# Masked gated cross-attention with layer norms and a quantised gated FFN

A Trainium2 kernel in Tile, and a series of changes to it. Each change is traced through the code, then its result is given.

The kernel ranks the 32 batches by the number of trailing keys they need, and at run time takes `short_attention` if every batch needs at least one key and fits its entry in `CAPS`, else `general_attention`. `short_attention` lists events with times for eight groups of four batches, sorts them and calls them in that order; PE does projections, scores, transposes and attention sums in PSUM, while Activation and DVE evacuate, and with Pool normalise and quantise, and SP moves data. Weight rows are quantised and transposed into `wgT`, `wuT` and `wdT` between the attention events. After the branch the FFN multiplies the quantised integer values, held in BF16, and adds the stored residual. Tile orders all accesses by the dependences it tracks and gives each tag its slots at first write.

## The inputs

The reference program's inputs, by name, type and shape:

~~~text
x: float32 [32, 100, 512]
ctx_1024: float32 [32, 722, 512]
mask_BxS2_bk1: bool [32, 722]
g_xattn: float32 [1]
g_ffn: float32 [1]
L0_xattn_W: float32 [512, 512]
L0_xattn_final_v: float32 [1, 512]
L0_ffn_clip_x: float32 [1]
L0_ffn_clip_down: float32 [1]
L0_ffn_w_gate: float32 [1408, 512]
L0_ffn_w_up: float32 [1408, 512]
L0_ffn_w_down: float32 [512, 1408]
~~~

## The kernel

This version passes the check below.

~~~python
import math
from contextlib import ExitStack
from functools import partial
import concourse.bass as bass
import concourse.tile as tile
from concourse import mybir
from concourse.masks import make_identity
from concourse._compat import with_exitstack
F32 = mybir.dt.float32
F32R = mybir.dt.float32r
BF16 = mybir.dt.bfloat16
I32 = mybir.dt.int32
U8 = mybir.dt.uint8
AF = mybir.ActivationFunctionType
ALU = mybir.AluOpType
AX = mybir.AxisListType
PSUM = bass.MemoryType.PSUM
P = 128
B, S, D = 32, 100, 512
S2 = 722
NL = 4
FF = 1408
NFC = D // P
NIC = FF // P
GB = 4
NG = B // GB
NP = B // 2
TB = GB * S
NT = B * S
NTT = NT // P
LN_EPS = 1e-5
QMAX = 127.0
MAGIC = 12582912.0
MASKED = -1e30
def _plan():
    order = [r for g in range(NG) for r in (g, B // 2 - 1 - g, B // 2 + g, B - 1 - g)]
    caps = []
    for r in order:
        u = (B - r) / (B + 1)
        c = S2 // 4 * (u + 0.75 * math.sqrt(u * (1.0 - u) / (B + 2))) + 1.0
        caps.append(min(S2 // 4, 2 * math.ceil(c / 2)))
    return order, caps
ORDER, CAPS = _plan()
NKG = [sum(CAPS[g * GB : (g + 1) * GB]) for g in range(NG)]
KMAX = max(CAPS)
NX = 16
def first_key(i):
    return sum(CAPS[i // GB * GB : i])
class Common:
    def __init__(self, nc, **kw):
        self.nc = nc
        self.__dict__.update(kw)
    def ln_stats(self, pool, src, mv, b):
        nc = self.nc
        st = pool.tile([S, nc.vector.BN_STATS_DIM], F32, tag="bnst", name=f"bnst{b}")
        nc.vector.bn_stats(st, src)
        nc.vector.bn_aggr(mv[:, b, :], st)
    def ln_rstd(self, mv, rstd, b0, n):
        nc, sl = self.nc, slice(b0, b0 + n)
        nc.gpsimd.tensor_scalar(rstd[:, sl], mv[:, sl, 1], LN_EPS, 1.0, ALU.add, ALU.mult)
        nc.gpsimd.tensor_tensor(rstd[:, sl], rstd[:, sl], self.nhalf[:, :n], ALU.pow)
    def ln_apply(self, dst, src, mv, rstd, b):
        self.nc.vector.tensor_scalar(dst, src, mv[:, b, 0:1], rstd[:, b : b + 1], ALU.subtract, ALU.mult)
    def weight_tile(self, pool, ps, src, row0, width, scale_col, dst):
        nc = self.nc
        pieces = [(c, min(D, width - c)) for c in range(0, width, D)]
        name = f"{dst.name}_{row0}"
        ws, wqs, inv = {}, {}, {}
        def load(k):
            c, n = pieces[k]
            ws[k] = pool.tile([P, n], F32, tag="wnat", bufs=4, name=f"wn_{name}_{c}")
            nc.sync.dma_start(out=ws[k], in_=src[row0 : row0 + P, c : c + n])
        def scale():
            big = pool.tile([P, len(pieces)], F32, tag="wbig", name=f"wb_{name}")
            for k in range(len(pieces)):
                nc.vector.tensor_reduce(big[:, k : k + 1], ws[k], AX.X, ALU.max, apply_absolute_value=True)
            if len(pieces) > 1:
                nc.vector.tensor_reduce(big[:, 0:1], big, AX.X, ALU.max)
            nc.vector.tensor_scalar_mul(scale_col, big[:, 0:1], 1.0 / QMAX)
            inv[0] = pool.tile([P, 1], F32, tag="winv", name=f"wi_{name}")
            nc.vector.reciprocal(inv[0], scale_col)
        def quantise(k):
            c, n = pieces[k]
            w = ws.pop(k)
            wqs[k] = pool.tile([P, n], BF16, tag="wq", bufs=4, name=f"wq_{name}_{c}")
            nc.gpsimd.tensor_scalar(w, w, inv[0], MAGIC, ALU.mult, ALU.add)
            nc.gpsimd.tensor_scalar(wqs[k], w, -MAGIC, 1.0, ALU.add, ALU.mult)
        def transpose(k):
            c0, m = pieces[k][0] // P, pieces[k][1] // P
            wq = wqs.pop(k)
            tp = ps.tile([P, m, P], BF16, tag="misc", name=f"wtp_{name}_{c0}")
            for c in range(m):
                nc.tensor.transpose(tp[:, c, :], wq[:, c * P : (c + 1) * P], self.identb)
            nc.scalar.copy(dst[:, c0 : c0 + m, row0 : row0 + P], tp)
        return load, scale, [(partial(quantise, k), partial(transpose, k)) for k in range(len(pieces))]
    def x2_prep(self, pool, ps, xn, i):
        nc = self.nc
        tp = ps.tile([P, NFC, S], F32, tag="misc", name=f"x2tp{i}")
        for c in range(NFC):
            nc.tensor.transpose(tp[:, c, :], xn[:, c * P : (c + 1) * P], self.ident[:S, :S])
        t = pool.tile([P, NFC * S], F32, tag="xs2", name=f"xs2_{i}")
        tp = tp.rearrange("p c s -> p (c s)")
        nc.scalar.copy(t, tp)
        nc.vector.tensor_reduce(self.amax[:, i : i + 1], tp, AX.X, ALU.max, apply_absolute_value=True)
        return lambda: nc.sync.dma_start(out=self.xn2_dram[bass.ds(self.batch(i), 1)].rearrange("o p n -> p (o n)"), in_=t)
    def weight_work(self):
        c = self
        work = [(c.w_gate, i * P, D, c.sg[:, i : i + 1], c.wgT) for i in range(NIC)]
        work += [(c.w_up, i * P, D, c.su[:, i : i + 1], c.wuT) for i in range(NIC)]
        work += [(c.w_down, i * P, FF, c.sd[:, i : i + 1], c.wdT) for i in range(NFC)]
        return work
def general_attention(tc, cm):
    nc = tc.nc
    KC = (S2 + P - 1) // P
    KLAST = S2 - (KC - 1) * P
    NFULL = (KC - 1) * P
    HALVES = ((0, 362), (362, 360))
    with ExitStack() as es:
        p2 = es.enter_context(tc.tile_pool(name="gp2", bufs=2))
        ps_k = es.enter_context(tc.tile_pool(name="gps_k", bufs=2, space=PSUM))
        ps_1 = es.enter_context(tc.tile_pool(name="gps_1", bufs=1, space=PSUM))
        wT = p2.tile([P, NFC, D], F32, name="wT", bufs=1)
        nc.sync.dma_start(out=wT, in_=cm.w_t.rearrange("(c p) h -> p c h", p=P))
        ctxT, vnat, msk, qT, kT, prob, pv, sums = ({} for _ in range(8))
        xr = cm.xr
        def load_x(g):
            for i in range(g * GB, (g + 1) * GB):
                cm.load_x(i)
        def load_ctx(b):
            v = cm.batch(b)
            c = p2.tile([P, S2 * NFC], F32, tag="ctxT", name=f"gctxT{b}")
            nc.sync.dma_start(out=c, in_=cm.ctx_t[bass.ds(v, 1)].rearrange("o p n -> p (o n)"))
            m = p2.tile([S, S2], U8, tag="mask", name=f"gmask{b}")
            nc.sync.dma_start(out=m, in_=cm.mask[bass.ds(v, 1), :].to_broadcast([S, S2]))
            t = p2.tile([P, KC, D], F32, tag="vnat", name=f"gvnat{b}")
            nc.sync.dma_start(out=t[:, : KC - 1, :],
                              in_=cm.ctx_nat[bass.ds(v, 1), :NFULL, :].rearrange("o (c p) d -> p (o c) d", p=P))
            nc.sync.dma_start(out=t[:KLAST, KC - 1, :],
                              in_=cm.ctx_nat[bass.ds(v, 1), NFULL:, :].rearrange("o p d -> p (o d)"))
            ctxT[b], msk[b], vnat[b] = c.rearrange("p (k c e) -> p k c e", c=NFC, e=2), m, t
        def ln1(g):
            for j in range(GB):
                cm.ln_stats(p2, xr[g * GB + j], cm.mv1, g * GB + j)
            cm.ln_rstd(cm.mv1, cm.rstd1, g * GB, GB)
        def ln2(g):
            cm.ln_rstd(cm.mv2, cm.rstd2, g * GB, GB)
            for j in range(GB):
                b = g * GB + j
                cm.ln_apply(xr[b], xr[b], cm.mv2, cm.rstd2, b)
                cm.x2_prep(p2, ps_1, xr[b], b)()
        def q_pair(pr):
            xnT = p2.tile([P, NFC, 2 * S], F32, tag="xnT", name=f"gxnT{pr}", bufs=1)
            for j in range(2):
                b = 2 * pr + j
                xn = p2.tile([S, D], F32, tag="xn", name=f"gxn{b}")
                cm.ln_apply(xn, xr[b], cm.mv1, cm.rstd1, b)
                tp = ps_1.tile([P, NFC, S], F32, tag="misc", name=f"gxtp{b}")
                for c in range(NFC):
                    nc.tensor.transpose(tp[:, c, :], xn[:, c * P : (c + 1) * P], cm.ident[:S, :S])
                nc.scalar.copy(xnT[:, :, j * S : (j + 1) * S], tp)
            q = p2.tile([P, NL, 2 * S], F32, tag="qT", name=f"gqT{pr}")
            for lp in range(NL // 2):
                qp = ps_1.tile([P, 2, 2 * S], F32, tag="misc", name=f"gqp{pr}_{lp}")
                for k in range(2):
                    l = 2 * lp + k
                    for c in range(NFC):
                        nc.tensor.matmul(qp[:, k, :], wT[:, c, l * P : (l + 1) * P], xnT[:, c, :],
                                         start=(c == 0), stop=(c == NFC - 1))
                for k in range(2):
                    l = 2 * lp + k
                    nc.vector.tensor_scalar(q[:, l, :], qp[:, k, :], 0.0, cm.fv[:, l : l + 1], ALU.max, ALU.mult)
            qT[pr] = q
        def k_proj(b, l):
            k = p2.tile([P, S2], F32, tag="kT", name=f"gkT{b}_{l}", bufs=3)
            for k0, n in HALVES:
                kp = ps_k.tile([P, n], F32, tag="kp", name=f"gkp{b}_{l}_{k0}")
                for c in range(NFC):
                    nc.tensor.matmul(kp, wT[:, c, l * P : (l + 1) * P],
                                     ctxT[b][:, k0 // 2 : (k0 + n) // 2, c, :],
                                     start=(c == 0), stop=(c == NFC - 1))
                if k0 == 0:
                    nc.scalar.activation(k[:, :n], kp, AF.Relu)
                else:
                    nc.vector.tensor_scalar_max(k[:, k0:], kp, 0.0)
            kT[b, l] = k
        def scores(b, l):
            k, pr = kT.pop((b, l)), b // 2
            sp = ps_1.tile([S, 2, 512], F32, tag="sc", name=f"gsc{b}_{l}")
            e = p2.tile([S, S2], F32, tag="prob", name=f"gprob{b}_{l}", bufs=3)
            for a, (k0, n) in enumerate(HALVES):
                nc.tensor.matmul(sp[:, a, :n], qT[pr][:, l, (b % 2) * S : (b % 2 + 1) * S], k[:, k0 : k0 + n],
                                 start=True, stop=True)
            for a, (k0, n) in enumerate(HALVES):
                nc.vector.scalar_tensor_tensor(e[:, k0 : k0 + n], msk[b][:, k0 : k0 + n], MASKED, sp[:, a, :n],
                                               ALU.mult, ALU.add)
            nmax = p2.tile([S, 1], F32, tag="nmax", name=f"gnmax{b}_{l}")
            nc.vector.tensor_reduce(nmax, e, AX.X, ALU.max, negate=True)
            if l == 0:
                sums[b] = p2.tile([S, NL], F32, tag="sums", name=f"gsums{b}")
            nc.scalar.activation(e, e, AF.Exp, bias=nmax, accum_out=sums[b][:, l : l + 1])
            prob[b, l] = e
        def prob_t(b, l):
            e = prob.pop((b, l))
            tp = ps_1.tile([P, 2, 512], F32, tag="pT", name=f"gpT{b}_{l}")
            eT = p2.tile([P, KC, S], F32, tag="eT", name=f"geT{b}_{l}")
            for c in range(KC - 1):
                nc.tensor.transpose(tp[:, 0, c * S : (c + 1) * S], e[:, c * P : (c + 1) * P], cm.ident[:S, :S])
            nc.tensor.transpose(tp[:KLAST, 1, :S], e[:, (KC - 1) * P :], cm.ident[:S, :S])
            nc.vector.tensor_copy(eT[:, : KC - 1, :].rearrange("p c s -> p (c s)"), tp[:, 0, : (KC - 1) * S])
            nc.scalar.copy(eT[:KLAST, KC - 1, :], tp[:KLAST, 1, :S])
            return eT
        def attend(b, l, eT):
            if l == 0:
                pv[b] = ps_1.tile([S, D], F32, tag="pv", name=f"gpv{b}")
            cols = slice(l * P, (l + 1) * P)
            for c in range(KC):
                kc = P if c < KC - 1 else KLAST
                nc.tensor.matmul(pv[b][:, cols], eT[:kc, c, :], vnat[b][:kc, c, cols],
                                 start=(c == 0), stop=(c == KC - 1))
            if l == NL - 1:
                r = p2.tile([S, NL], F32, tag="r", name=f"gr{b}")
                nc.vector.reciprocal(r, sums.pop(b))
                nc.vector.tensor_scalar_mul(r, r, cm.tanh_x[:S])
                for ll in range(NL):
                    cols = slice(ll * P, (ll + 1) * P)
                    nc.vector.scalar_tensor_tensor(xr[b][:, cols], pv[b][:, cols], r[:, ll : ll + 1], xr[b][:, cols],
                                                   ALU.mult, ALU.add)
                nc.sync.dma_start(out=cm.x2_dram[bass.ds(cm.batch(b), 1)].rearrange("o s d -> s (o d)"), in_=xr[b])
                cm.ln_stats(p2, xr[b], cm.mv2, b)
        weights = cm.weight_work()
        load_ctx(0)
        load_x(1)
        load_ctx(1)
        ln1(0)
        ln1(1)
        steps = [(b, l) for b in range(B) for l in range(NL)]
        n = len(steps)
        for i in range(n + 2):
            if i < n:
                b, l = steps[i]
                k_proj(b, l)
                if i == 0:
                    q_pair(0)
            eT = prob_t(*steps[i - 2]) if i >= 2 else None
            if 1 <= i <= n:
                scores(*steps[i - 1])
            if i >= 2:
                pb, pl = steps[i - 2]
                attend(pb, pl, eT)
                if pl == NL - 1:
                    if pb + 2 < B:
                        load_ctx(pb + 2)
                    if pb % GB == GB - 1:
                        g = pb // GB
                        ln2(g)
                        if g + 2 < NG:
                            load_x(g + 2)
                            ln1(g + 2)
            if i < n:
                if b % 2 == 1 and l == 1 and b // 2 + 1 < B // 2:
                    q_pair(b // 2 + 1)
                elif weights and b >= 2:
                    load, scale, parts = cm.weight_tile(p2, ps_1, *weights.pop(0))
                    for k in range(len(parts)):
                        load(k)
                    scale()
                    for part in parts:
                        for step in part:
                            step()
        assert not weights
def short_attention(tc, cm):
    nc = tc.nc
    with ExitStack() as es:
        p2 = es.enter_context(tc.tile_pool(name="w2", bufs=2))
        ps = es.enter_context(tc.tile_pool(name="wps", bufs=2, space=PSUM))
        nmask = p2.tile([B, KMAX], BF16, name="nmask", bufs=1)
        cH, cL, xn1, xT, qT, kT, val, prob, xn2, store, bias = ({} for _ in range(11))
        xr = cm.xr
        def load_ctx(g):
            for i in range(g * GB, (g + 1) * GB):
                cm.load_ctx(i)
        def load_v(i):
            v, val[i] = cm.batch(i), []
            for c in range(chunks(i)):
                t = p2.tile([P, D], F32, tag="v", name=f"v{i}_{c}", bufs=11)
                k0 = S2 - (chunks(i) - c) * P
                nc.sync.dma_start(out=t, in_=cm.ctx_nat[bass.ds(v, 1), k0 : k0 + P, :].rearrange("o p d -> p (o d)"))
                val[i].append(t)
        def chunks(i):
            return (CAPS[i] + P - 1) // P
        def split_ctx(g, each=False):
            cH[g] = p2.tile([P, NFC, NKG[g]], F32R, tag="cH", name=f"cH{g}", bufs=1)
            cL[g] = p2.tile([P, NFC, NKG[g]], F32R, tag="cL", name=f"cL{g}", bufs=1)
            pieces = [(first_key(i), CAPS[i]) for i in range(g * GB, (g + 1) * GB)] if each else [(0, NKG[g])]
            for k0, n in pieces:
                r = cm.raw[:, k0 * NFC : (k0 + n) * NFC].rearrange("p (k c e) -> p c k e", c=NFC, e=2)
                H, L = (t[g][:, :, k0 : k0 + n].rearrange("p c (k e) -> p c k e", e=2) for t in (cH, cL))
                nc.scalar.copy(H, r)
                nc.vector.tensor_tensor(L, r, H.bitcast(F32), ALU.subtract)
        def normalise(dst, src, mv, rstd, i):
            nb = p2.tile([S, 1], F32, tag="nb", name=f"nb_{dst.name}", bufs=3)
            nc.vector.scalar_tensor_tensor(nb, mv[:, i, 0:1], -1.0, rstd[:, i : i + 1], ALU.mult, ALU.mult)
            nc.scalar.activation(dst, src, AF.Identity, bias=nb, scale=rstd[:, i : i + 1])
        def ln1(i, n):
            for k in range(i, i + n):
                cm.ln_stats(p2, xr[k], cm.mv1, k)
            cm.ln_rstd(cm.mv1, cm.rstd1, i, n)
        def x_apply(i):
            xn1[i] = p2.tile([S, D], F32, tag="xn", name=f"xn{i}")
            normalise(xn1[i], xr[i], cm.mv1, cm.rstd1, i)
        def x_prep(i):
            g, j = i // GB, i % GB
            if j == 0:
                xT[g] = tuple(p2.tile([P, NFC, TB], F32R, tag=f"xT{n}", name=f"xT{n}{g}", bufs=1) for n in "HL")
            xn = xn1.pop(i)
            tp = ps.tile([P, NFC, S], F32, tag="misc", name=f"xtp{i}")
            for c in range(NFC):
                nc.tensor.transpose(tp[:, c, :], xn[:, c * P : (c + 1) * P], cm.ident[:S, :S])
            H, L = (t[:, :, j * S : (j + 1) * S] for t in xT[g])
            nc.scalar.copy(H, tp)
            nc.vector.tensor_tensor(L, tp, H.bitcast(F32), ALU.subtract)
        def project(dst, l, H, L):
            cols = slice(l * P, (l + 1) * P)
            terms = [(w, t, c) for w, t in ((cm.wH, H), (cm.wL, H), (cm.wH, L)) for c in range(NFC)]
            for n, (w, t, c) in enumerate(terms):
                nc.tensor.matmul(dst, w[:, c, cols], t[:, c, :], start=(n == 0), stop=(n == len(terms) - 1))
        def q_proj(g, l):
            if l == 0:
                qT[g] = p2.tile([P, NL, TB], F32, tag="qT", name=f"qT{g}")
            qp = ps.tile([P, TB], F32, tag="kp", name=f"qp{g}_{l}")
            project(qp, l, *xT[g])
            nc.vector.tensor_scalar(qT[g][:, l, :], qp, 0.0, cm.fv[:, l : l + 1], ALU.max, ALU.mult)
        def k_proj(g, l):
            if l == 0:
                kT[g] = p2.tile([P, NL, NKG[g]], F32, tag="kT", name=f"kT{g}")
            kp = ps.tile([P, NKG[g]], F32, tag="kp", name=f"kp{g}_{l}")
            project(kp, l, cH[g], cL[g])
            nc.scalar.activation(kT[g][:, l, :], kp, AF.Relu)
        units = [(i, h0, NL // chunks(i)) for i in range(B) for h0 in range(0, NL, NL // chunks(i))]
        of_group = [[n for n, u in enumerate(units) if u[0] // GB == g] for g in range(NG)]
        def scores(n):
            i, h0, nh = units[n]
            g, j, c = i // GB, i % GB, CAPS[i]
            w, k0 = chunks(i) * P, first_key(i)
            sp = ps.tile([S, nh, w], F32, tag="sc", name=f"sc{n}")
            nc.tensor.matmul(sp[:, :, :c], cm.pick[:, i : i + 1].to_broadcast([B, S]),
                             nmask[:, KMAX - c :].rearrange("b (o k) -> b o k", o=1).to_broadcast([B, nh, c]),
                             start=True, stop=False)
            for h in range(nh):
                nc.tensor.matmul(sp[:, h, :c], qT[g][:, h0 + h, j * S : (j + 1) * S], kT[g][:, h0 + h, k0 : k0 + c],
                                 start=False, stop=(h == nh - 1))
            e = p2.tile([S, nh, w], F32, tag="e", name=f"e{n}", bufs=3)
            if c < w:
                nc.gpsimd.memset(e[:, :, : w - c], 0.0)
            nmax = p2.tile([S, nh], F32, tag="nmax", name=f"nmax{n}")
            nc.vector.tensor_reduce(nmax, sp[:, :, :c], AX.X, ALU.max, negate=True)
            sums = p2.tile([S, nh], F32, tag="sums", name=f"sums{n}", bufs=3)
            for h in range(nh):
                nc.scalar.activation(e[:, h, w - c :], sp[:, h, :c], AF.Exp, bias=nmax[:, h : h + 1],
                                     accum_out=sums[:, h : h + 1])
            prob[n] = e, sums
        def prob_t(n):
            e, sums = prob[n]
            e = e.rearrange("s h k -> s (h k)")
            tp = ps.tile([P, 4, S], F32, tag="pT", name=f"pT{n}", bufs=1)
            for c in range(4):
                nc.tensor.transpose(tp[:, c, :], e[:, c * P : (c + 1) * P], cm.ident[:S, :S])
            eT = p2.tile([P, 4, S], F32, tag="eT", name=f"eT{n}")
            nc.scalar.copy(eT, tp)
            r = p2.tile([S, units[n][2], 1], F32, tag="r", name=f"r{n}")
            nc.vector.reciprocal(r[:, :, 0], sums)
            nc.vector.tensor_scalar_mul(r, r, cm.tanh_x[:S])
            prob[n] = eT, r
        def attend(n):
            i, h0, nh = units[n]
            eT, r = prob.pop(n)
            m = chunks(i)
            pv = ps.tile([S, nh, P], F32, tag="pv", name=f"pv{n}", bufs=1)
            for h in range(nh):
                cols = slice((h0 + h) * P, (h0 + h + 1) * P)
                for c in range(m):
                    nc.tensor.matmul(pv[:, h, :], eT[:, h * m + c, :], val[i][c][:, cols],
                                     start=(c == 0), stop=(c == m - 1))
            t = p2.tile([S, nh, P], F32, tag="av", name=f"av{n}")
            nc.vector.tensor_tensor(t, pv, r.to_broadcast([S, nh, P]), ALU.mult)
            xs = xr[i][:, h0 * P : (h0 + nh) * P]
            nc.gpsimd.tensor_tensor(xs, xs, t.rearrange("s h d -> s (h d)"), ALU.add)
        def ln2(i):
            cm.ln_stats(p2, xr[i], cm.mv2, i)
            cm.ln_rstd(cm.mv2, cm.rstd2, i, 1)
        def x2_apply(i):
            xn2[i] = p2.tile([S, D], F32, tag="xn2", name=f"xn2_{i}")
            normalise(xn2[i], xr[i], cm.mv2, cm.rstd2, i)
        def x2_prep(i):
            store[i] = cm.x2_prep(p2, ps, xn2.pop(i), i)
        def store_x2(i):
            nc.sync.dma_start(out=cm.x2_dram[bass.ds(cm.batch(i), 1)].rearrange("o s d -> s (o d)"), in_=xr[i])
        def store_xn2(i):
            store.pop(i)()
        ev = []
        def at(time, fn, *a):
            ev.append((time, len(ev), fn, a))
        nc.vector.tensor_scalar_mul(nmask, cm.mrow[:, S2 - KMAX :], MASKED)
        at(-2.0, split_ctx, 0, True)
        for g in range(NG):
            t0 = 8.0 * g
            for l in range(NL):
                at(t0 + (4.5 if g == 0 else 0.5) + l, q_proj, g, l)
                at(t0 + (0.5 if g == 0 else 4.5) + l, k_proj, g, l)
            for j in range(GB):
                i = g * GB + j
                at(t0 + 3.2 + 1.6 * j, load_v, i)
                if g > 0:
                    at(t0 - 11.8 + 2 * j, cm.load_x, i)
                if j % 2 == 0:
                    at(t0 - 6.0 + 1.5 * j, ln1, i, 2)
                at(t0 - 5.0 + j, x_apply, i)
                at(t0 - 3.9 + j, x_prep, i)
            if g > 0:
                at(t0 + 0.1, split_ctx, g)
                at(t0 - 6.0, load_ctx, g)
            nu = len(of_group[g])
            for k, n in enumerate(of_group[g]):
                t = t0 + 8.05 + 8.0 * k / nu
                at(t, scores, n)
                at(t + 1.4, prob_t, n)
                at(t + 2.4, attend, n)
                if k + 1 == nu or units[of_group[g][k + 1]][0] != units[n][0]:
                    i = units[n][0]
                    at(t + 3.3, ln2, i)
                    at(t + 4.0, x2_apply, i)
                    at(t + 4.9, x2_prep, i)
                    at(t + 4.4, store_x2, i)
                    at(t + 5.6, store_xn2, i)
        work = cm.weight_work()
        pieces = sum((w[2] + D - 1) // D for w in work)
        t = 1.0
        for w in work:
            load, scale, steps = cm.weight_tile(p2, ps, *w)
            dt = 57.0 / pieces
            for k in range(len(steps)):
                at(t + k * dt, load, k)
            last = t + (len(steps) - 1) * dt
            at(last + 1.2, scale)
            for k, (quantise, transpose) in enumerate(steps):
                at(last + 1.6 + k * dt, quantise)
                at(last + 3.4 + k * dt, transpose)
            t += len(steps) * dt
        for _, _, fn, a in sorted(ev, key=lambda e: e[:2]):
            fn(*a)
@with_exitstack
def gated_xattn_ffn(ctx: ExitStack, tc: tile.TileContext, x, ctx_nat, ctx_t, mask, plan, g_xattn, g_ffn,
                    w_t, final_v, clip_x, clip_down, w_gate, w_up, w_down, out):
    nc = tc.nc
    const = ctx.enter_context(tc.tile_pool(name="const", bufs=1))
    dram = ctx.enter_context(tc.tile_pool(name="dram", bufs=1, space=bass.MemoryType.DRAM))
    x2_dram = dram.tile([B, S, D], F32, name="x2d", tag="x2d")
    xn2_dram = dram.tile([B, P, NFC * S], F32, name="xn2d", tag="xn2d")
    es_w = ExitStack()
    wgu = es_w.enter_context(tc.tile_pool(name="wgu", bufs=1, side="right"))
    wgT = wgu.tile([P, NFC, FF], BF16, name="wgT")
    wuT = wgu.tile([P, NFC, FF], BF16, name="wuT")
    wdT = const.tile([P, NIC, D], BF16, name="wdT")
    sg = const.tile([P, NIC], F32, name="sg")
    su = const.tile([P, NIC], F32, name="su")
    sd = const.tile([P, NFC], F32, name="sd")
    es_a = ExitStack()
    apool = es_a.enter_context(tc.tile_pool(name="att", bufs=1, side="right"))
    mrow = apool.tile([B, S2], U8, name="mrow")
    nc.sync.dma_start(out=mrow, in_=mask)
    pl = const.tile([B, 2 * B + 2], F32, name="plan")
    nc.scalar.dma_start(out=pl, in_=plan)
    place, caps, index, tie = pl[:, :B], pl[0:1, B : 2 * B], pl[:, 2 * B : 2 * B + 1], pl[:, 2 * B + 1 :]
    es_s = ExitStack()
    start = es_s.enter_context(tc.tile_pool(name="start", bufs=1))
    wT = start.tile([P, NFC, D], F32, name="wT")
    for l in range(NL):
        nc.scalar.dma_start(out=wT[:, :, l * P : (l + 1) * P],
                            in_=w_t[:, l * P : (l + 1) * P].rearrange("(c p) h -> p c h", p=P))
    back = start.tile([B, S2], F32, name="back")
    nc.gpsimd.iota(back, [[-1, S2]], base=S2, channel_multiplier=0, allow_small_or_imprecise_dtypes=True)
    ident = const.tile([P, P], F32, name="ident")
    make_identity(nc, ident)
    ones = const.tile([P, P], F32, name="ones")
    nc.vector.memset(ones, 1.0)
    keys = apool.tile([B, 1], F32, name="keys")
    nc.vector.scalar_tensor_tensor(back, mrow, 0.0, back, ALU.is_equal, ALU.mult)
    nc.vector.tensor_reduce(keys, back, AX.X, ALU.max)
    skey = apool.tile([B, 1], F32, name="skey")
    nc.vector.tensor_scalar(skey, keys, float(B), tie, ALU.mult, ALU.add)
    diag = apool.tile([B, B], F32, name="diag")
    nc.vector.tensor_scalar_mul(diag, ident[:B, :B], skey)
    perm = const.tile([1, B], I32, name="perm")
    fits = apool.tile([1, B], F32, name="fits")
    flag = apool.tile([1, 1], I32, name="flag")
    pick = apool.tile([B, B], BF16, name="pick")
    with tc.tile_pool(name="ps_0", bufs=1, space=PSUM) as ps_0:
        krow = ps_0.tile([B, B], F32, name="krow")
        nc.tensor.matmul(krow, ones[:B, :B], diag, start=True, stop=True)
        nc.vector.tensor_scalar(diag, krow, skey, None, ALU.is_gt)
        rank = apool.tile([B, 1], F32, name="rank")
        nc.vector.tensor_reduce(rank, diag, AX.X, ALU.add)
        nc.vector.tensor_scalar(diag, place, rank, None, ALU.is_equal)
        row = ps_0.tile([1, 2, B], F32, name="row")
        nc.tensor.matmul(row[:, 0, :], index, diag, start=True, stop=True)
        nc.tensor.matmul(row[:, 1, :], keys, diag, start=True, stop=True)
        nc.vector.tensor_copy(perm, row[:, 0, :])
        nc.vector.tensor_tensor(fits, row[:, 1, :], caps, ALU.is_le)
        nc.vector.scalar_tensor_tensor(fits, row[:, 1, :], 1.0, fits, ALU.is_ge, ALU.mult)
        nc.vector.tensor_reduce(flag, fits, AX.X, ALU.min)
    nc.vector.tensor_copy(pick, diag)
    regs = {}
    def batch(i):
        if i not in regs:
            regs[i] = nc.values_load(perm[0:1, i : i + 1], engines=[mybir.EngineType.SP], min_val=0, max_val=B - 1,
                                     skip_runtime_bounds_check_because="a batch's index, by its rank")
        return regs[i]
    raw_ctx = apool.tile([P, max(NKG) * NFC], F32, name="raw_ctx")
    xtiles = [apool.tile([S, D], F32, name=f"x{n}") for n in range(NX)]
    xr = {i: xtiles[i % NX] for i in range(B)}
    def load_ctx(i):
        k0, n = first_key(i) * NFC, CAPS[i] * NFC
        nc.sync.dma_start(out=raw_ctx[:, k0 : k0 + n],
                          in_=ctx_t[bass.ds(batch(i), 1), :, S2 * NFC - n :].rearrange("o p n -> p (o n)"))
    def load_x(i):
        nc.sync.dma_start(out=xr[i], in_=x[bass.ds(batch(i), 1)].rearrange("o p d -> p (o d)"))
    for i in range(GB):
        load_ctx(i)
    for i in range(GB):
        load_x(i)
    wH = apool.tile([P, NFC, D], F32R, name="wH")
    wL = apool.tile([P, NFC, D], F32R, name="wL")
    for l in range(NL):
        cols = slice(l * P, (l + 1) * P)
        nc.scalar.copy(wH[:, :, cols], wT[:, :, cols])
        nc.vector.tensor_tensor(wL[:, :, cols], wT[:, :, cols], wH[:, :, cols].bitcast(F32), ALU.subtract)
    es_s.close()
    identb = const.tile([P, P], BF16, name="identb")
    nc.vector.tensor_copy(identb, ident)
    nmagic = const.tile([P, 1], F32, name="nmagic")
    nc.gpsimd.memset(nmagic, -MAGIC)
    pmagic = const.tile([P, 1], F32, name="pmagic")
    nc.gpsimd.memset(pmagic, MAGIC)
    nhalf = const.tile([S, GB], F32, name="nhalf")
    nc.gpsimd.memset(nhalf, -0.5)
    amax = const.tile([P, B], F32, name="amax")
    raw = const.tile([P, 4], F32, name="raw")
    for j, src in enumerate((g_xattn, g_ffn, clip_x, clip_down)):
        nc.gpsimd.dma_start(out=raw[:, j : j + 1], in_=src.rearrange("(o n) -> o n", o=1).to_broadcast([P, 1]))
    act = const.tile([P, 4], F32, name="act")
    nc.scalar.activation(act[:, 2:4], raw[:, 2:4], AF.Sigmoid)
    nc.scalar.activation(act[:, 0:2], raw[:, 0:2], AF.Tanh)
    tanh_x, tanh_f, sig_x, sig_d = (act[:, j : j + 1] for j in range(4))
    fv = const.tile([P, NL], F32, name="fv")
    nc.gpsimd.dma_start(out=fv, in_=final_v)
    mv1 = apool.tile([S, B, 2], F32, name="mv1")
    rstd1 = apool.tile([S, B], F32, name="rstd1")
    mv2 = apool.tile([S, B, 2], F32, name="mv2")
    rstd2 = apool.tile([S, B], F32, name="rstd2")
    cm = Common(nc, ident=ident, identb=identb, nhalf=nhalf, amax=amax, tanh_x=tanh_x, fv=fv, xr=xr, w_t=w_t, wH=wH, wL=wL,
                mv1=mv1, rstd1=rstd1, mv2=mv2, rstd2=rstd2, x2_dram=x2_dram, xn2_dram=xn2_dram,
                w_gate=w_gate, w_up=w_up, w_down=w_down, wgT=wgT, wuT=wuT, wdT=wdT, sg=sg, su=su, sd=sd,
                batch=batch, load_x=load_x, load_ctx=load_ctx, raw=raw_ctx, ctx_nat=ctx_nat, ctx_t=ctx_t, mask=mask, mrow=mrow, pick=pick)
    ok = nc.values_load(flag[0:1, 0:1], min_val=0, max_val=1,
                        skip_runtime_bounds_check_because="the least of zeros and ones")
    first = dict(regs)
    with tc.If(ok == 1, preferred_fallthrough_block=True) as cond:
        short_attention(tc, cm)
    with cond.Else():
        regs.clear()
        regs.update(first)
        general_attention(tc, cm)
    es_a.close()
    small = ctx.enter_context(tc.tile_pool(name="small", bufs=1))
    def global_scale(pool, ps, parts, sig, name):
        mx = pool.tile([P, 1], F32, name=f"mx_{name}")
        nc.vector.tensor_reduce(mx, parts, AX.X, ALU.max)
        row = ps.tile([1, P], F32, name=f"row_{name}", tag="gs", bufs=1)
        nc.tensor.transpose(row, mx, ident)
        gm = pool.tile([1, 1], F32, name=f"gm_{name}")
        nc.vector.tensor_reduce(gm, row, AX.X, ALU.max)
        col = ps.tile([P, 1], F32, name=f"col_{name}", tag="gs", bufs=1)
        nc.tensor.matmul(col, ones[0:1, :], gm, start=True, stop=True)
        sc = pool.tile([P, 1], F32, name=f"sc_{name}")
        nc.vector.tensor_scalar(sc, col, sig, 1.0 / QMAX, ALU.mult, ALU.mult)
        inv = pool.tile([P, 1], F32, name=f"inv_{name}")
        nc.vector.reciprocal(inv, sc)
        return sc, inv
    hpool = ctx.enter_context(tc.tile_pool(name="h", bufs=1))
    h = hpool.tile([P, NIC, NT], F32, name="h")
    hmax = small.tile([P, NG * NIC], F32, name="hmax")
    with tc.tile_pool(name="ffn", bufs=2) as fp, tc.tile_pool(name="ps_f", bufs=3, space=PSUM) as ps_f:
        xs, xq = {}, {}
        def load(g):
            xs[g] = fp.tile([P, GB, NFC, S], F32, name=f"xs{g}", tag="xs")
            nc.sync.dma_start(out=xs[g], in_=xn2_dram[g * GB : (g + 1) * GB].rearrange("j p (c s) -> p j c s", c=NFC))
        def quantise_x(g, parts):
            xq[g] = fp.tile([P, GB, NFC, S], BF16, name=f"xq{g}", tag="xq")
            n = NFC // parts
            for c in range(0, NFC, n):
                t, q = xs[g][:, :, c : c + n, :], xq[g][:, :, c : c + n, :]
                nc.scalar.activation(t, t, AF.Identity, bias=pmagic, scale=sx_inv)
                nc.vector.tensor_scalar(t, t, MAGIC + QMAX, MAGIC - QMAX - 1.0, ALU.min, ALU.max)
                if parts > 1:
                    nc.vector.tensor_scalar(q, t, MAGIC, None, ALU.subtract)
                else:
                    nc.gpsimd.tensor_scalar(q, t, -MAGIC, 1.0, ALU.add, ALU.mult)
        load(0)
        load(1)
        sx, sx_inv = global_scale(small, ps_f, amax, sig_x, "x")
        sgx = small.tile([P, NIC], F32, name="sgx")
        sux = small.tile([P, NIC], F32, name="sux")
        quantise_x(0, NFC)
        nc.vector.tensor_scalar_mul(sgx, sg, sx)
        nc.vector.tensor_scalar_mul(sux, su, sx)
        for g in range(NG):
            for i in range(NIC):
                gp = ps_f.tile([P, TB], F32, name=f"gp{g}_{i}", tag="gp")
                up = ps_f.tile([P, TB], F32, name=f"up{g}_{i}", tag="up")
                for dst, w in ((gp, wgT), (up, wuT)):
                    for c in range(NFC):
                        nc.tensor.matmul(dst, w[:, c, i * P : (i + 1) * P], xq[g][:, :, c, :],
                                         start=(c == 0), stop=(c == NFC - 1))
                hs = h[:, i, g * TB : (g + 1) * TB]
                sl = fp.tile([P, TB], F32, name=f"sl{g}_{i}", tag="sl")
                nc.scalar.activation(sl, gp, AF.Silu, scale=sgx[:, i : i + 1])
                nc.vector.scalar_tensor_tensor(hs, up, sux[:, i : i + 1], sl, ALU.mult, ALU.mult)
                nc.vector.tensor_reduce(hmax[:, g * NIC + i : g * NIC + i + 1], hs, AX.X, ALU.max,
                                        apply_absolute_value=True)
                if i == 2 and g + 1 < NG:
                    quantise_x(g + 1, 1)
                if i == 4 and g + 2 < NG:
                    load(g + 2)
    es_w.close()
    with tc.tile_pool(name="o", bufs=4) as op, tc.tile_pool(name="ps_o", bufs=4, space=PSUM) as ps_o:
        sdp = ps_o.tile([P, D], F32, name="sdp", tag="sdp", bufs=1)
        for c in range(NFC):
            dg = op.tile([P, P], F32, name=f"dg{c}", tag="dg")
            nc.gpsimd.tensor_scalar(dg, ident, sd[:, c : c + 1], 1.0, ALU.mult, ALU.mult)
            nc.tensor.matmul(sdp[:, c * P : (c + 1) * P], ones, dg, start=True, stop=True)
        sh, sh_inv = global_scale(small, ps_o, hmax, sig_d, "h")
        shf = small.tile([P, 1], F32, name="shf")
        oscale = small.tile([P, D], F32, name="oscale")
        x2 = {}
        def load2(t):
            x2[t] = op.tile([P, D], F32, name=f"x2_{t}", tag="x2")
            nc.sync.dma_start(out=x2[t], in_=x2_dram.rearrange("b s d -> (b s) d")[t * P : (t + 1) * P, :])
        for t in range(3):
            load2(t)
        for t in range(NTT):
            hs = h[:, :, t * P : (t + 1) * P]
            hq = op.tile([P, NIC, P], BF16, name=f"hq{t}", tag="hq", bufs=3)
            nc.vector.tensor_scalar(hs, hs, sh_inv, MAGIC, ALU.mult, ALU.add)
            nc.vector.tensor_scalar(hs, hs, MAGIC + QMAX, MAGIC - QMAX - 1.0, ALU.min, ALU.max)
            nc.scalar.activation(hq, hs, AF.Identity, bias=nmagic)
            if t == 0:
                nc.vector.tensor_scalar_mul(shf, sh, tanh_f)
                nc.vector.tensor_scalar_mul(oscale, sdp, shf)
            if t + 3 < NTT:
                load2(t + 3)
            o = ps_o.tile([P, D], F32, name=f"o{t}", tag="o", bufs=3)
            for i in range(NIC):
                nc.tensor.matmul(o, hq[:, i, :], wdT[:, i, :], start=(i == 0), stop=(i == NIC - 1))
            os = op.tile([P, D], F32, name=f"os{t}", tag="os")
            nc.vector.tensor_tensor(os, o, oscale, ALU.mult)
            nc.gpsimd.tensor_tensor(os, os, x2.pop(t), ALU.add)
            nc.sync.dma_start(out=out[t * P : (t + 1) * P, :], in_=os)
def kernel(**inputs):
    import numpy as np
    import concourse.bacc as bacc
    from concourse.bass_utils import run_bass_kernel_spmd
    a = {k: np.asarray(v) for k, v in inputs.items()}
    arrays = {
        "x": a["x"],
        "ctx_nat": a["ctx_1024"],
        "ctx_t": a["ctx_1024"].reshape(B, S2 // 2, 2, NFC, P).transpose(0, 4, 1, 3, 2).reshape(B, P, S2 * NFC),
        "mask": a["mask_BxS2_bk1"],
        "plan": np.stack([np.array(ORDER + CAPS + [b, B - 1 - b], np.float32) for b in range(B)]),
        "g_xattn": a["g_xattn"],
        "g_ffn": a["g_ffn"],
        "w_t": a["L0_xattn_W"].T,
        "final_v": a["L0_xattn_final_v"].reshape(NL, P).T,
        "clip_x": a["L0_ffn_clip_x"],
        "clip_down": a["L0_ffn_clip_down"],
        "w_gate": a["L0_ffn_w_gate"],
        "w_up": a["L0_ffn_w_up"],
        "w_down": a["L0_ffn_w_down"],
    }
    nc = bacc.Bacc("TRN2", target_bir_lowering=False, num_devices=1)
    feeds, args = {}, []
    for name, v in arrays.items():
        v = np.ascontiguousarray(v)
        feeds[f"in_{name}_dram"] = v
        args.append(nc.dram_tensor(f"in_{name}_dram", v.shape, mybir.dt.from_np(v.dtype), kind="ExternalInput").ap())
    args.append(nc.dram_tensor("out_0_dram", (NT, D), F32, kind="ExternalOutput").ap())
    with tile.TileContext(nc) as tc:
        gated_xattn_ffn(tc, *args)
    r = run_bass_kernel_spmd(nc, [feeds], core_ids=[0])
    return r.results[0]["out_0_dram"].reshape(B, S, D)
~~~

## The check

Each version is built for the chip and then run in the instruction-level simulator with its race detector on. The run must end, and the outputs must be finite and agree with the reference within bounds. A version can fail by a data race (a PSUM bank conflict among them), a semaphore race, a deadlock, NaN or inf, wrong values, a read of memory that it has not written, or a refusal by the build. The simulator fills memory that was never written with NaN and refuses most reads of bytes that still belong to an earlier tile. Tile gives a tile its slot at its first write; tiles of one tag take their slots in the order in which the code first writes them, while other ready work may be reordered; a deadlock over slots is found when the kernel is built.

## Change 1, to the kernel above

~~~diff
--- before.py
+++ after.py
@@ -414,8 +414,8 @@
                     at(t0 - 11.8 + 2 * j, cm.load_x, i)
                 if j % 2 == 0:
                     at(t0 - 6.0 + 1.5 * j, ln1, i, 2)
-                at(t0 - 5.0 + j, x_apply, i)
-                at(t0 - 3.9 + j, x_prep, i)
+                at(t0 - (1.2 if g == 1 else 5.0) + (0.3 if g == 1 else 1) * j, x_apply, i)
+                at(t0 - (0.45 if g == 1 else 3.9) + (0.25 if g == 1 else 1) * j, x_prep, i)
             if g > 0:
                 at(t0 + 0.1, split_ctx, g)
                 at(t0 - 6.0, load_ctx, g)
~~~

The change moves group 1's `x_apply` and `x_prep` events later and closer together, leaving the other groups' times as they were. Two things are to be checked: whether the third `xn` tile of group 1 can obtain one of the tag's two slots although its `x_apply` is written before `x_prep(4)`, and whether all four slices of `xT[1]` are written before `q_proj(1, 0)` reads them.

Tag `xn` has the pool's `bufs=2`. With `t0` = 8, `x_apply` of batches 4 to 7 stands at 6.8, 7.1, 7.4 and 7.7, and `x_prep` at 7.55, 7.8, 8.05 and 8.3. The third tile's first write, the `AF.Identity` activation at 7.4, needs batch 4's slot, whose last readers are the four transposes of `x_prep(4)`. Those transposes read batch 4's tile and `cm.ident` and write a `misc` tile; none of them needs batch 6. Since the slot is given at the first write and other ready work may go ahead, the transposes run while the activation waits. Batch 7 needs batch 5's slot, and `x_prep(5)` reads nothing of batch 7.

`xT[1]` is made in `x_prep(4)`, where `j == 0`, and each `x_prep` writes one 100-column slice of H and of L. All eight writes are written by 8.3, and `q_proj(1, 0)` at 8.5 depends on them. The single `xTH` and `xTL` slots come from `xT[0]`, last read by `q_proj(0, 3)` at 7.5, which needs no group 1 tile.

Verdict: it passes the check.

Result: the version passed the check.

## Change 2, to the kernel above

~~~diff
--- before.py
+++ after.py
@@ -366,6 +366,7 @@
             for c in range(4):
                 nc.tensor.transpose(tp[:, c, :], e[:, c * P : (c + 1) * P], cm.ident[:S, :S])
             eT = p2.tile([P, 4, S], F32, tag="eT", name=f"eT{n}")
+            yield 0.1
             nc.scalar.copy(eT, tp)
             r = p2.tile([S, units[n][2], 1], F32, tag="r", name=f"r{n}")
             nc.vector.reciprocal(r[:, :, 0], sums)
@@ -381,12 +382,15 @@
                 for c in range(m):
                     nc.tensor.matmul(pv[:, h, :], eT[:, h * m + c, :], val[i][c][:, cols],
                                      start=(c == 0), stop=(c == m - 1))
+            yield 0.25
             t = p2.tile([S, nh, P], F32, tag="av", name=f"av{n}")
             nc.vector.tensor_tensor(t, pv, r.to_broadcast([S, nh, P]), ALU.mult)
+            yield 0.18
             xs = xr[i][:, h0 * P : (h0 + nh) * P]
             nc.gpsimd.tensor_tensor(xs, xs, t.rearrange("s h d -> s (h d)"), ALU.add)
         def ln2(i):
             cm.ln_stats(p2, xr[i], cm.mv2, i)
+            yield 0.2
             cm.ln_rstd(cm.mv2, cm.rstd2, i, 1)
         def x2_apply(i):
             xn2[i] = p2.tile([S, D], F32, tag="xn2", name=f"xn2_{i}")
~~~

The change puts `yield` statements into `prob_t`, `attend` and `ln2` of `short_attention`, which makes them generator functions, and leaves the event loop as it was. Two things are to be checked: whether the loop's `fn(*a)` runs the bodies of these three functions to their end, and whether `mv2` and `rstd2` are written before `normalise` reads them in `x2_apply`.

A Python function whose body holds `yield` returns a generator when called, and none of its statements runs until that generator is advanced. The loop's body is `fn(*a)`, which discards what the call returns. So `prob_t`, `attend` and `ln2` emit no instruction at all: no transposes, no `pv`, no addition into `xr`, no second statistics. `scores`, `x2_apply`, `x2_prep` and the stores hold no `yield` and are emitted in full.

In `short_attention`, `mv2` is written only by `cm.ln_stats(p2, xr[i], cm.mv2, i)` and `rstd2` only by `cm.ln_rstd(cm.mv2, cm.rstd2, i, 1)`, both inside `ln2`. The writes in `general_attention` belong to the `cond.Else()` branch. `x2_apply(0)`, at 9.65 + 4.0 = 13.65, calls `normalise`, whose first instruction takes `mv[:, i, 0:1]` as its first input. On this branch nothing has written those bytes.

The missing attention sum in `xr` is a second fault. It would show only in `out`, after the FFN, so the read of `mv2` is met first.

Verdict: it reads memory that it has not written, or goes out of bounds.

Result: the version read memory that it had not written, or went out of bounds.

~~~text
RuntimeError: Attempt to read data for sbuf tensor mv2_193 (id: 55) accessed memory that's uninitialized
~~~

## Change 3, on top of change 1

~~~diff
--- before.py
+++ after.py
@@ -446,8 +446,9 @@
                 at(last + 1.6 + k * dt, quantise)
                 at(last + 3.4 + k * dt, transpose)
             t += len(steps) * dt
-        for _, _, fn, a in sorted(ev, key=lambda e: e[:2]):
-            fn(*a)
+        with tc.manual_schedule(engines={mybir.EngineType.PE,mybir.EngineType.DVE,mybir.EngineType.Activation,mybir.EngineType.Pool,mybir.EngineType.SP}):
+            for _, _, fn, a in sorted(ev, key=lambda e: e[:2]):
+                fn(*a)
 @with_exitstack
 def gated_xattn_ffn(ctx: ExitStack, tc: tile.TileContext, x, ctx_nat, ctx_t, mask, plan, g_xattn, g_ffn,
                     w_t, final_v, clip_x, clip_down, w_gate, w_up, w_down, out):
~~~

The change wraps the event loop of `short_attention` in `tc.manual_schedule` for PE, DVE, Activation, Pool and SP. Two things are to be checked: whether every wait for a slot of `xn`, `xT` or `misc` can be met with the compute engines in written order, and whether SP's written order of loads and stores closes no cycle through the slots of `v` and `wnat`.

Group 1's `x_apply` stands at 6.8, 7.1, 7.4 and 7.7, its `x_prep` at 7.55, 7.8, 8.05 and 8.3. Activation stands at 7.4 until `x_prep(4)` frees one of two `xn` slots. PE gets there through `q_proj(0, 3)` at 7.5, which also frees `xT[0]`; a `misc` slot is free because the weight tile of 6.08 was copied out before 7.4. At 7.7 Activation needs `x_prep(5)`. `misc` then holds batch 4's tile and the weight tile of 7.75, but batch 4's H copy and L subtraction stand at 7.55, ahead of 7.7 on both engines, so batch 5 gets that slot. Later groups write `xT` at `t0` - 3.9, after `q_proj` at `t0` - 4.5. Every wait ends.

`quantise` frees `wnat`. One-piece rows load at t, quantise at t + 1.6, and the next loads at t + 1.68. A `w_down` row loads three pieces, quantises the first at t + 4.95, and the next row loads at t + 5.03: three of four slots. At most nine of eleven `v` tiles await their last `attend`. SP waits only for work written earlier.

Verdict: it passes the check.

Result: the version passed the check.

## Change 4, to the kernel above

~~~diff
--- before.py
+++ after.py
@@ -446,8 +446,9 @@
                 at(last + 1.6 + k * dt, quantise)
                 at(last + 3.4 + k * dt, transpose)
             t += len(steps) * dt
-        for _, _, fn, a in sorted(ev, key=lambda e: e[:2]):
-            fn(*a)
+        with tc.manual_schedule(engines={mybir.EngineType.PE}):
+            for _, _, fn, a in sorted(ev, key=lambda e: e[:2]):
+                fn(*a)
 @with_exitstack
 def gated_xattn_ffn(ctx: ExitStack, tc: tile.TileContext, x, ctx_nat, ctx_t, mask, plan, g_xattn, g_ffn,
                     w_t, final_v, clip_x, clip_down, w_gate, w_up, w_down, out):
~~~

The change wraps the event loop of `short_attention` in `tc.manual_schedule` for PE alone. Two things are to be checked: whether group 1's `x_prep` transposes can all obtain `misc` slots in PE's written order while `xT[0]` is held until `q_proj(0, 3)`, and whether each `pT` and `pv` tile, with one slot per tag, is released without needing a later PE instruction.

`x_prep` reads its `misc` tile with `nc.scalar.copy(H, tp)` and a subtraction into L. For group 1 both write `xT[1]`, and `xTH` and `xTL` have one slot each, held by `xT[0]` until `q_proj(0, 3)`. With `dt` = 57.0 / 34 = 1.68, PE's written order is `x_prep(4)` 4.1, first weight transpose 4.4, `q_proj(0, 0)` 4.5, `x_prep(5)` 5.1, `q_proj(0, 1)` 5.5, second weight transpose 6.08, `x_prep(6)` 6.1, `q_proj(0, 2)` 6.5, `x_prep(7)` 7.1, `q_proj(0, 3)` 7.5.

Batch 4's tile takes one of two `misc` slots and keeps it. The first weight tile takes the other; Activation is not held to written order, so its copy into `wgT` can run and free it. Batch 5's tile takes that slot, and its copy too waits for `xTH`. The second weight transpose finds both slots held, so PE stops at 6.08. `q_proj(0, 3)` is behind it, `xT[0]` stays, and the circle is closed.

`pT` drains into `eT`, whose slots need only `attend(n - 2)`, and `pv` drains on DVE into `av`. Neither needs later PE work, but PE never reaches them.

Verdict: it deadlocks.

Result: the version deadlocked.

~~~text
DeadlockException: Deadlock detected!
Tile e3_819 (needed by I-820, InstMemset from kernel.py::354) is waiting for a slot of tag 'e' of pool 'w2' (bufs=3); all of that tag's slots are held by e0_563, e1_637, e2_722.
Tile xTH1_399 (needed by I-406, InstTensorCopy from kernel.py::320) is waiting for a slot of tag 'xTH' of pool 'w2' (bufs=1); all of that tag's slots are held by xTH0_229.
Tile wtp_wgT_65_128_0_487 (needed by I-488, InstMatmult from kernel.py::93) is waiting for a slot of tag 'misc' of pool 'wps' (bufs=2); all of that tag's slots are held by xtp4_401, xtp5_452.
Tile xn8_690 (needed by I-693, InstActivation from kernel.py::303) is waiting for a slot of tag 'xn' of pool 'w2' (bufs=2); all of that tag's slots are held by xn6_448, xn7_481.
[cut]
~~~

## Change 5, to the kernel above

~~~diff
--- before.py
+++ after.py
@@ -446,8 +446,9 @@
                 at(last + 1.6 + k * dt, quantise)
                 at(last + 3.4 + k * dt, transpose)
             t += len(steps) * dt
-        for _, _, fn, a in sorted(ev, key=lambda e: e[:2]):
-            fn(*a)
+        with tc.manual_schedule(engines={mybir.EngineType.PE,mybir.EngineType.DVE,mybir.EngineType.Activation,mybir.EngineType.Pool}):
+            for _, _, fn, a in sorted(ev, key=lambda e: e[:2]):
+                fn(*a)
 @with_exitstack
 def gated_xattn_ffn(ctx: ExitStack, tc: tile.TileContext, x, ctx_nat, ctx_t, mask, plan, g_xattn, g_ffn,
                     w_t, final_v, clip_x, clip_down, w_gate, w_up, w_down, out):
~~~

The change wraps the event loop of `short_attention` in `tc.manual_schedule` for PE, DVE, Activation and Pool, leaving SP out. Two things are to be checked: whether the loads that SP issues into `v` and `wnat` can always obtain slots, and whether the copies that free group 1's `misc` tiles can write `xT[1]` without waiting for a `q_proj(0, l)` that PE's written order places later.

A `wnat` slot is freed by `quantise` on Pool, which needs `inv[0]` from `scale` on DVE. In written order at most three of its four slots, and at most nine of the eleven `v` slots, are unreleased. A `v` slot is freed by `attend` on PE. So these loads stall only if PE, DVE or Pool stops for another reason.

The single `xTH` slot is held by `xT[0]` until `q_proj(0, 3)` at 7.5, while `x_prep(4)` stands at 4.1. Its `nc.scalar.copy(H, tp)` is the first write of the new `xTH` tile, so Activation stops there, with batch 4's tile in one of two `misc` slots. PE goes on to the first weight transpose at 4.4, which takes the other. Its copy into `wgT` is behind the stopped copy on Activation. PE passes `q_proj(0, 0)` at 4.5 and stops at `x_prep(5)`, 5.1, with no `misc` slot.

`q_proj(0, 1)` to `q_proj(0, 3)`, at 5.5 to 7.5, are behind that, so `xT[0]` is never released and the circle closes. DVE stands at batch 4's subtraction, which reads H; the third row's `scale` at 5.55 never runs, the third to sixth rows fill `wnat`, and the seventh load waits.

Verdict: it deadlocks.

Result: the version deadlocked.

~~~text
DeadlockException: Deadlock detected!
Tile wn_wgT_65_768_0_704 (needed by I-705, InstDMACopy from kernel.py::72) is waiting for a slot of tag 'wnat' of pool 'w2' (bufs=4); all of that tag's slots are held by wn_wgT_65_256_0_415, wn_wgT_65_384_0_485, wn_wgT_65_512_0_549, wn_wgT_65_640_0_601.
Tile xTH1_399 (needed by I-406, InstTensorCopy from kernel.py::320) is waiting for a slot of tag 'xTH' of pool 'w2' (bufs=1); all of that tag's slots are held by xTH0_229.
Tile xtp5_452 (needed by I-453, InstMatmult from kernel.py::318) is waiting for a slot of tag 'misc' of pool 'wps' (bufs=2); all of that tag's slots are held by wtp_wgT_65_0_0_417, xtp4_401.
If the tiles on a line above must be live at the same time, raise bufs= for their tag or give some of them another tag.
  line 697, in kernel: with tile.TileContext(nc) as tc:
~~~

## Change 6, on top of change 3

~~~diff
--- before.py
+++ after.py
@@ -446,7 +446,7 @@
                 at(last + 1.6 + k * dt, quantise)
                 at(last + 3.4 + k * dt, transpose)
             t += len(steps) * dt
-        with tc.manual_schedule(engines={mybir.EngineType.PE,mybir.EngineType.DVE,mybir.EngineType.Activation,mybir.EngineType.Pool,mybir.EngineType.SP}):
+        with tc.manual_schedule(engines={mybir.EngineType.PE}):
             for _, _, fn, a in sorted(ev, key=lambda e: e[:2]):
                 fn(*a)
 @with_exitstack
~~~

The change narrows the engine set of `tc.manual_schedule` from five engines to PE alone. Two things are to be checked: whether PE's written order of `x_prep`, `q_proj` and weight transposes can always obtain `misc` slots while the other engines are reordered, and whether the `xn` slots that group 1's `x_apply` needs are released by transposes PE can reach.

Leaving out `scores(0)` at 8.05, which uses no `misc` tile, PE's order near group 1 is `q_proj(0, 3)` 7.5, `x_prep(4)` 7.55, a weight transpose 7.75, `x_prep(5)` 7.8, `x_prep(6)` 8.05, `x_prep(7)` 8.3, `q_proj(1, 0)` 8.5. A batch tile in `misc` is read by the copy and subtraction into `xT[1]`, whose slots `q_proj(0, 3)` has released by then. A weight tile is copied into `wgT`, `wuT` or `wdT`, which contend for no slot. An `x2_prep` tile goes to `xs2`, freed by an SP store. Later groups write `xT` at `t0` - 3.9, after `q_proj` at `t0` - 4.5. So no `misc` tile needs a later PE instruction, however the other engines are reordered, and two slots suffice.

`xn` has two slots, first written in the order of batches 4, 5, 6, 7. Batches 4 and 5 take the slots left by `x_prep(2)` and `x_prep(3)`, at -1.9 and -0.9. Batch 6 needs the transposes at 7.55 and batch 7 those at 7.8. PE reaches `x_prep(4)` and `x_prep(5)` without either tile, and only `x_prep(6)` and `x_prep(7)`, written after, read them.

Verdict: it passes the check.

Result: the version passed the check.

## Change 7, on top of change 3

~~~diff
--- before.py
+++ after.py
@@ -446,7 +446,7 @@
                 at(last + 1.6 + k * dt, quantise)
                 at(last + 3.4 + k * dt, transpose)
             t += len(steps) * dt
-        with tc.manual_schedule(engines={mybir.EngineType.PE,mybir.EngineType.DVE,mybir.EngineType.Activation,mybir.EngineType.Pool,mybir.EngineType.SP}):
+        with tc.manual_schedule(engines={mybir.EngineType.PE,mybir.EngineType.DVE,mybir.EngineType.Activation,mybir.EngineType.Pool}):
             for _, _, fn, a in sorted(ev, key=lambda e: e[:2]):
                 fn(*a)
 @with_exitstack
~~~

The change removes SP from the engine set of `tc.manual_schedule`, keeping PE, DVE, Activation and Pool. Two things are to be checked: whether SP's loads into `raw_ctx`, `v` and `wnat`, if reordered, still leave every consumer in the written order able to proceed, and whether group 1's third `x_apply` can wait for an `xn` slot on Activation without blocking the transposes that release it.

`raw_ctx` is a single tile: `load_ctx(g)` stands at `t0` - 6.0, after the previous `split_ctx`, at -2.0 for group 0 and `t0` - 7.9 from then on. Tile tracks that write-after-read and the next `split_ctx`'s read, so moving the DMA cannot break it. `v` and `wnat` give slots in written order within the tag, whatever SP does between tags. A `wnat` load has at most two earlier tiles whose `quantise` is written after it, against four slots; `v` has at most nine unreleased of eleven. Each load therefore depends only on consumers written before it, and each consumer's load can always be issued.

`x_apply(6)` at 7.4 stops Activation until a `xn` slot is free. PE needs nothing from Activation after 7.4 to run `q_proj(0, 3)` at 7.5 and `x_prep(4)` at 7.55: DVE evacuates `kp`, and the weight tile of 6.08 has left `misc`. At 7.7 `x_apply(7)` waits for `x_prep(5)`; the weight tile of 7.75 holds one `misc` slot, and batch 4's copy and subtraction, at 7.55 on both engines, free the other. Both waits end.

Verdict: it passes the check.

Result: the version passed the check.
